# A change to a kernel

A Trainium2 kernel in raw Bass. Each change is traced through the code before it is run; then its result is given, and at the end why.

## The inputs

From the reference program:

~~~python
kernel_name = 'mk_decoder_postln_d1_seqx_r4_51a430'
~~~

The reference program's inputs, by name, type and shape:

~~~text
x: float32 [4, 1024, 256]
ctx_1024: float32 [4, 154, 256]
L0_attn_W_in: float32 [1024, 256]
L0_attn_conv_w: float32 [512, 1, 4]
L0_attn_conv_b: float32 [512]
L0_attn_W_x: float32 [33, 512]
L0_attn_A_log: float32 [512, 16]
L0_attn_D_param: float32 [512]
L0_attn_W_dt: float32 [512, 1]
L0_attn_b_dt: float32 [512]
L0_attn_W_out: float32 [256, 512]
L0_xattn_Wq: float32 [256, 16, 16]
L0_xattn_Wk: float32 [256, 16, 16]
L0_xattn_Wv: float32 [256, 16, 16]
L0_xattn_bq: float32 [16, 16]
L0_xattn_bk: float32 [16, 16]
L0_xattn_bv: float32 [16, 16]
L0_xattn_Wo: float32 [16, 16, 256]
L0_xattn_bo: float32 [256]
L0_ffn_gate_W: float32 [256, 4]
L0_ffn_gate_b: float32 [4]
L0_ffn_W1: float32 [4, 256, 256]
L0_ffn_b1: float32 [4, 256]
L0_ffn_g1: float32 [4, 256]
L0_ffn_be1: float32 [4, 256]
L0_ffn_W2: float32 [4, 256, 256]
L0_ffn_b2: float32 [4, 256]
L0_ffn_g2: float32 [4, 256]
L0_ffn_be2: float32 [4, 256]
~~~

## The kernel

This version passes the check below. Parts that the changes do not touch are left out, as marked.

~~~python
import concourse.bass as bass
from concourse import mybir
from contextlib import ExitStack
import math
import numpy as np
F32 = mybir.dt.float32
BF16 = mybir.dt.bfloat16
ALU = mybir.AluOpType
ACT = mybir.ActivationFunctionType
AX = mybir.AxisListType
P = 128
BATCH, L, DM = 4, 1024, 256
DI, NS, TAPS = 512, 16, 4
CT = DI // P
# ... lines 15 to 17 left out
TC = 256
HALO = TAPS - 1
CPB = L // TC
NCH = BATCH * CPB
CTT = TC // P
PARTS = 3
BC = 2 * NS
PROJ = PARTS * BC + 1
LN_EPS = 1e-5
PAR = {"A_log": (0, NS), "conv_w": (64, TAPS), "conv_b": (80, 1), "D": (84, 1), "W_dt": (88, 1), "b_dt": (92, 1)}
MASKS = 96
PAR_COLS = 98
NL = L // HALF
NH, HD, S = 16, 16, 154
BLK = 32
HG = P // BLK
G = NH // HG
# ... lines 35 to 38 left out
def mamba_block(nc, x, xT, w_in, w_x, w_out, par, ident_sb, ident, sel_bc, sel_p, bc_dram, x1, ahead, s_ahead, ps, early, late, shared,
                w, ctxT):
    with ExitStack() as ctx:
        def sb(name, shape, dt=F32):
            return ctx.enter_context(nc.sbuf_tensor(name, shape, dt))
        def sem(name):
            return ctx.enter_context(nc.semaphore(name))
# ... lines 46 to 51 stand in the diff
        USERS = [(n, h) for n in range(NS) for h in range(2)]
        EMIT = []
        for n in range(NS):
            if n in KEPT:
# ... lines 56 to 58 left out
        w_ssm, diag_w, xi, w_gate, xT_sb, w_x_sb = (early[n] for n in ("w_ssm", "diag_w", "xi", "w_gate", "xT", "w_x"))
        dt_sb, u_sb, c_bc = (early[n] for n in ("dt", "u", "c_bc"))
# ... lines 61 to 63 left out
        ones = sb("ones", [1, P])
# ... lines 65 to 70 left out
        xs = sb("xs", [P, 2, CT, TC])
        gate = sb("gate", [P, 2, CTT, DI])
        relu = sb("relu", [P, CT, TC])
# ... lines 74 to 86 left out
        yg = sb("yg", [P, CTT, DI])
        y_sb = sb("y_sb", [P, CTT, DI])
# ... lines 89 to 92 left out
        squares = relu[:, 0, :]
# ... lines 94 to 99 left out
        b_ps = [ps[:, k, :] for k in range(2)]
        bu_ps = [ps[:, 2 + k, :] for k in range(3)]
        y_ps = ps[:, 5:5 + CTT, :].rearrange("p a n -> p (a n)")
        w_ps = ps[:, 7, :]
        def col(name, j, k=0):
            first, per = PAR[name]
            return par_sb[:, first + j * per + k:first + j * per + k + 1]
        s_in_w = sem("s_in_w")
        s_ident = sem("s_ident")
        s_xi = sem("s_xi")
        s_xic = sem("s_xic")
        s_halo = sem("s_halo")
        s_v = sem("s_v")
# ... lines 113 to 118 stand in the diff
        s_cb = [[sem(f"s_cb{q}{h}") for h in range(2)] for q in range(2)]
        s_x1 = [sem(f"s_x1{q}") for q in range(2)]
        s_cst = sem("s_cst")
        s_par = sem("s_par")
        s_in = sem("s_in")
        s_xc = sem("s_xc")
        s_zc = sem("s_zc")
# ... lines 126 to 132 left out
        s_abs = sem("s_abs")
        s_sp = sem("s_sp")
        s_dt = sem("s_dt")
        s_u = sem("s_u")
# ... lines 137 to 160 left out
        s_ones = sem("s_ones")
# ... lines 162 to 169 left out
        def at(i, per, more=0):
            b, r = i
            return r * per + more if b is None else b * (CPB * per) + (r * per + more)
# ... lines 173 to 178 left out
        def bu_bank(i, n, h):
            return bu_ps[at(i, len(USERS), USERS.index((n, h))) % 3]
# ... lines 181 to 187 left out
        def is_first(i):
            return i[0] is None and i[1] == 0
# ... lines 190 to 200 left out
        def _(sp):
# ... lines 202 to 208 left out
            def load_c(k):
# ... lines 210 to 214 left out
                if not is_first(k):
# ... lines 216 to 223 left out
            def turn(i, prepare, finish, settle):
                k = shift(i, 1)
                if i[0] is not None or i[1] + 2 < NCH:
                    sp.wait_ge(s_in, at(i, 4, 4))
# ... lines 228 to 234 left out
                if i[1] == NCH - 2:
                    sp.wait_ge(s_in, 4 * NCH)
# ... lines 237 to 255 left out
            for dst, src in ahead:
                sp.dma_start(dst, src).then_inc(s_ahead, 16)
# ... lines 258 to 264 left out
        def _(pe):
            def in_proj(k, pair):
                q = k[1] % 2
                if pair == 0:
                    pe.wait_ge(s_xT[q], loads(k))
                    if not is_first(k):
                        pe.wait_ge(s_abs, at(k, 2 * CT, 0))
                        pe.wait_ge(s_r, at(k, CTT, 0))
                else:
                    pe.wait_ge(s_xic, at(k, 2, 1))
# ... lines 275 to 279 left out
                last.then_inc(s_xi, 1)
            def conv(k, pair):
                first = k[1] % CPB == 0
                if pair == 0:
                    pe.wait_ge(s_xic, at(k, 2, 2))
                    if not first:
                        pe.wait_ge(s_halo, k[1] - k[1] // CPB)
                else:
                    pe.wait_ge(s_xc, at(k, CT, 2))
# ... lines 289 to 295 left out
                last.then_inc(s_in, 1)
            def z_tile(k, t):
                if t == 0:
                    pe.wait_ge(s_xc, at(k, CT, CT))
                else:
                    pe.wait_ge(s_zc, at(k, CTT, t))
# ... lines 302 to 304 left out
                last.then_inc(s_in, 1)
            def project(k):
                pe.wait_ge(s_silu, at(k, 1, 1))
                pe.wait_ge(s_zc, at(k, CTT, CTT))
# ... lines 309 to 316 left out
            def y_back(k, t):
                if t == 0:
                    more = k[0] is not None or k[1] + 2 < NCH
                    pe.wait_ge(s_y, at(k, 16, 48))
                    pe.wait_ge(s_abs, at(k, 2 * CT, 6 * CT) if more else 2 * CT * NCH)
# ... lines 322 to 355 left out
            def add_state(i, n):
                if n == 0:
                    pe.wait_ge(s_y, at(i, 16, 32))
                if n == SKIP_AT:
                    for t in range(CTT):
                        for j in range(CT):
                            nc.tensor.matmul(y_ps[:, t * DI + j * P:t * DI + (j + 1) * P],
                                             xs[:, i[1] % 2, j, t * P:(t + 1) * P], diag_D[:, j, :],
                                             start=False, stop=False, skip_group_check=True)
                pe.wait_ge(s_sc, at(i, NS, RING + n + 1))
                for t in range(CTT):
                    for j in range(CT):
                        last = nc.tensor.matmul(y_ps[:, t * DI + j * P:t * DI + (j + 1) * P],
                                                state_c[:, n % RING, j, t * P:(t + 1) * P], ident_sb[:, :],
                                                start=n == 0 and j == 0, stop=n == NS - 1, is_transpose=True,
                                                skip_group_check=True)
                last.then_inc(s_sum, 1)
            def context(u):
# ... lines 374 to 379 left out
                for t in range(TT // 2):
                    last = nc.tensor.matmul(w_ps[:, t * P:(t + 1) * P], stage[:, half * (TT // 2) + t, c * P:(c + 1) * P],
                                            ident_sb[:, :], start=t == 0, stop=True, is_transpose=True, skip_group_check=True)
                last.then_inc(s_xt, 1)
            def keys(h):
                if h == 0:
                    pe.wait_ge(s_ahead, len(ahead) * 16)
                    pe.wait_ge(s_ctx, 16)
                    pe.wait_ge(s_abs, 2 * CT * NCH)
                else:
                    pe.wait_ge(s_r, CTT * NCH)
                for e in range(2):
                    g = 2 * h + e
                    for c in range(KT):
                        last = nc.tensor.matmul(w_ps[:, e * TC:e * TC + S], w["wk"][:, c, g * P:(g + 1) * P], ctx_sb[:, c, :],
# ... lines 395 to 408 left out
            def values(rem):
                if not rem:
                    pe.wait_ge(s_ones, 1)
                    pe.wait_ge(s_xtc, NL * KT)
                    for c in range(KT):
                        nc.tensor.matmul(w_ps[:, :], ctx_sb[:, c, 0:SM], w["wv"][:, c, :], start=c == 0, stop=False)
                    nc.tensor.matmul(w_ps[:, :], ones[0:1, 0:SM], w["bv"][0:1, :], start=False, stop=True).then_inc(s_kv, 1)
                    return
                pe.wait_ge(s_kvc, 2)
                for j in range(HG):
                    dst = w_ps[BLK * j:BLK * j + SR, 0:P].rearrange("p (g c) -> p g c", c=BLK)
# ... lines 420 to 422 left out
                    last = nc.tensor.matmul(dst, ones[0:1, 0:SR], mine(w["bv"][0:1, :]), start=False, stop=True)
                last.then_inc(s_kv, 1)
            def round_max(r):
# ... lines 426 to 428 left out
                elif r < TOP - 1:
                    pe.wait_ge(s_max, r)
                elif r == TOP - 1:
# ... lines 432 to 434 left out
                elif r == TOP + 1:
                    pe.wait_ge(s_max, r)
                elif r == TOP + 2:
# ... lines 438 to 441 left out
                t, pair = r // 2, 2 * (r % 2)
                for m in range(2):
                    for j in range(HG):
                        rows = slice(BLK * j, BLK * (j + 1))
                        last = nc.tensor.matmul(ps[:, base + j, m * S:(m + 1) * S], qT[rows, pair + m, t * P:(t + 1) * P],
                                                kT[rows, pair + m, :], start=True, stop=True)
# ... lines 448 to 454 left out
            def turn(i, prepare, finish, settle):
# ... lines 456 to 472 left out
                for n in range(NS):
                    if n + 2 < NS:
                        b_row(i, n + 2)
                    elif prepare:
# ... lines 477 to 479 left out
                    elif finish:
                        add_state(last, NS + n - LAG)
                    for place, what in work:
                        if place == n:
# ... lines 484 to 489 stand in the diff
                for e in range(2):
                    j = 2 * pair + e
                    for c in range(KT):
# ... lines 493 to 508 stand in the diff
                last = nc.tensor.matmul(w_ps[0:PROJ, 0:TC], w_x_sb[:, j, :], xs[:, 0, j, :], start=j == 0, stop=j == CT - 1)
            last.then_inc(s_proj, 1)
            pe.wait_ge(s_projc, 1)
            nc.tensor.matmul(bu_ps[2][:, 0:TC], sel_p_sb[:, :], proj[:, 0, :], start=True, stop=True)
            nc.tensor.matmul(y_ps[:, 0:TC], sel_p_sb[:, :], proj[:, 0, :], start=True, stop=True).then_inc(s_step, 1)
            pe.wait_ge(s_gate_w, 16)
            pe.wait_ge(s_projc, 2)
            for t, dst in ((0, w_ps[:, :]), (1, y_ps[:, DI:2 * DI])):
                for c in range(KT):
                    last = nc.tensor.matmul(dst, xT_sb[:, 0, c, t * P:(t + 1) * P], w_gate[:, c, :],
                                            start=c == 0, stop=c == KT - 1)
                last.then_inc(s_in, 1)
# ... lines 521 to 526 stand in the diff
            turns(pe, turn)
            last = (None, NCH - 1)
            add_state(last, NS - 3)
            round_max(0)
# ... lines 531 to 549 left out
        def _(act):
            def take_xi(k, pair):
                if pair == 0 and k[1]:
                    act.wait_ge(s_in, at(k, 4, -2))
                    if k[1] % CPB:
                        nc.scalar.activation(xi[:, :, 0:HALO], xi[:, :, TC:TC + HALO], ACT.Copy).then_inc(s_halo, 1)
                        act.wait_ge(s_halo, k[1] - k[1] // CPB)
                act.wait_ge(s_xi, at(k, 2, pair + 1))
                nc.scalar.activation(xi[:, 2 * pair:2 * pair + 2, HALO:HALO + TC],
                                     w_ps[:, :].rearrange("p (j n) -> p j n", j=2), ACT.Copy).then_inc(s_xic, 1)
            def take_conv(k, h):
                act.wait_ge(s_in, at(k, 4, h + 1))
                if h == 0 and (k[0] is not None or k[1] >= 2):
                    act.wait_ge(s_sum, at(k, NS, RING + 2 - 2 * NS))
                for e in range(2):
                    j = 2 * h + e
                    nc.scalar.activation(xs[:, k[1] % 2, j, :], w_ps[:, e * TC:(e + 1) * TC], ACT.Identity,
                                         bias=col("conv_b", j)).then_inc(s_xc, 1)
            def take_z(k):
                act.wait_ge(s_in, at(k, 4, 3))
                nc.scalar.activation(zc[:, :], w_ps[:, :], ACT.Copy).then_inc(s_zc, 1)
            def silus(k):
                q = k[1] % 2
                nc.scalar.preload_act_table_set("silu_and_others")
                act.wait_ge(s_xc, at(k, CT, CT))
                nc.scalar.activation(xs[:, q, :, :], xs[:, q, :, :], ACT.Silu).then_inc(s_silu, 1)
                act.wait_ge(s_in, at(k, 4, 2 + CTT))
                act.wait_ge(s_y, at(k, 16, 16))
                nc.scalar.activation(gate[:, q, 1, :], w_ps[:, :], ACT.Silu).then_inc(s_zc, 1)
                if k[1] == 1:
                    nc.scalar.activation(gate[:, 0, :, :], gate[:, 0, :, :], ACT.Silu).then_inc(s_gate, 1)
                act.wait_ge(s_zc, at(k, CTT, 1))
                nc.scalar.activation(gate[:, q, 0, :], zc[:, :], ACT.Silu).then_inc(s_gate, 1)
                nc.scalar.preload_act_table_set("natural_log_exp_and_others")
            def copies(k):
                act.wait_ge(s_proj, at(k, 1, 1))
                nc.scalar.activation(proj[:, k[1] % 2, :], w_ps[0:PROJ, 0:TC], ACT.Copy).then_inc(s_projc, 1)
                nc.scalar.activation(lead[:, :], w_ps[0:PARTS * BC, 0:TC], ACT.Identity,
                                     scale=par_sb[0:PARTS * BC, MASKS:MASKS + 1]).then_inc(s_projc, 1)
            def first_decay(k):
                act.wait_ge(s_arg, at(k, 1, 1))
                nc.scalar.activation(first_dA[:, k[1] % 2, :, :], first_dA[:, k[1] % 2, :, :], ACT.Exp).then_inc(s_dA, 1)
            def next_lead(k):
                act.wait_ge(s_split, at(k, 2, 1))
                nc.scalar.activation(lead[:, :], rest[:, :], ACT.Identity,
                                     scale=par_sb[0:PARTS * BC, MASKS + 1:MASKS + 2]).then_inc(s_lead, 1)
            def terms(k, j):
                if j == 0:
                    act.wait_ge(s_step, at(k, 1, 1))
                nc.scalar.activation(dt_sb[:, k[1] % 2, j, :], w_ps[:, 0:TC], ACT.Abs,
                                     scale=col("W_dt", j), bias=col("b_dt", j)).then_inc(s_abs, 1)
                nc.scalar.activation(relu[:, j, :], w_ps[:, 0:TC], ACT.Relu,
                                     scale=col("W_dt", j), bias=col("b_dt", j)).then_inc(s_abs, 1)
            def softplus(k):
                d = dt_sb[:, k[1] % 2, :, :]
                act.wait_ge(s_abs, at(k, 2 * CT, 2 * CT))
                nc.scalar.activation(d, d, ACT.Exp, scale=-1.0).then_inc(s_sp, 1)
                act.wait_ge(s_sp, at(k, 2, 1))
                nc.scalar.activation(d, d, ACT.Ln, bias=1.0).then_inc(s_sp, 1)
            def take_y_back(k, t):
                act.wait_ge(s_yb, at(k, CTT, t + 1))
                nc.scalar.activation(y_sb[:, t, :], w_ps[:, :], ACT.Copy).then_inc(s_yc, 1)
            def take_sum(k, t):
                act.wait_ge(s_out, at(k, CTT, t + 1))
                nc.scalar.activation(res[:, k[1] % 2, t, :], w_ps[:, 0:DM], ACT.Copy,
                                     accum_out=total[:, t:t + 1]).then_inc(s_r, 1)
            def spreads(k):
                act.wait_ge(s_mv, at(k, 1, 1))
                for t in range(CTT):
                    if k[1] or t:
                        act.wait_ge(s_st, at(k, CTT, t))
                    nc.scalar.activation(squares, res[:, k[1] % 2, t, :], ACT.Square, bias=mean[:, t:t + 1],
                                         accum_out=spread[:, t:t + 1]).then_inc(s_st, 1)
            def normalise(k):
                act.wait_ge(s_nw, at(k, 6, 6))
                for t in range(CTT):
                    tile = res[:, k[1] % 2, t, :]
                    nc.scalar.activation(tile, tile, ACT.Identity, scale=rstd[:, t:t + 1],
                                         bias=shift_sb[:, t:t + 1]).then_inc(s_norm, 1)
            def guess(k):
                act.wait_ge(s_nw, at(k, 6, 1))
                nc.scalar.activation(lnv[:, :], var[:, :], ACT.Ln).then_inc(s_ln, 1)
                act.wait_ge(s_ln, at(k, 2, 1))
                nc.scalar.activation(rstd[:, :], lnv[:, :], ACT.Exp, scale=-0.5).then_inc(s_ln, 1)
# ... lines 634 to 645 stand in the diff
                    psum_decay(i, n - 1)
            def psum_decay(i, n):
                for h in range(2):
                    act.wait_ge(s_scan, bu_free(i, n, h))
                    bank = bu_bank(i, n, h)[:, :].rearrange("p (j n) -> p j n", j=2)
                    nc.scalar.activation(bank[:, :, 0], zeros[:, :], ACT.Copy)
                    for e in range(2):
                        j = 2 * h + e
                        nc.scalar.activation(bank[:, e, 1:], dt_sb[:, i[1] % 2, j, 1:], ACT.Exp,
                                             scale=negA[:, j * NS + n:j * NS + n + 1]).then_inc(s_decay, 1)
            def take_context(u):
                half, c = u // KT, u % KT
                act.wait_ge(s_xt, u + 1)
                nc.scalar.activation(x1T[:, c, half * HALF:(half + 1) * HALF], w_ps[:, :], ACT.Copy).then_inc(s_xtc, 1)
            def take_keys(h):
# ... lines 661 to 664 left out
                for e in range(2):
                    g = 2 * h + e
                    nc.scalar.activation(kT[:, g, :], w_ps[:, e * TC:e * TC + S], ACT.Identity,
                                         bias=w["bqk"][:, G + g:G + g + 1]).then_inc(s_kp, 1)
            def spare_keys():
                act.wait_ge(s_kp, G)
                act.wait_ge(s_clear, 1)
                for j in range(HG):
                    rows = slice(BLK * j, BLK * (j + 1))
                    nc.scalar.activation(kTr[rows, :, BLK * j:BLK * j + SR], kT[rows, :, SM:S], ACT.Copy).then_inc(s_kvc, 1)
            def take_values(rem):
                act.wait_ge(s_kv, 3 if rem else 2)
                if not rem:
                    nc.scalar.activation(v_sb[:, :, :].rearrange("p h c -> p (h c)"), w_ps[:, :], ACT.Copy).then_inc(s_kvc, 2)
                    return
                act.wait_ge(s_clear, 2)
                for j in range(HG):
                    rows = slice(BLK * j, BLK * j + SR)
                    nc.scalar.activation(v_rem[rows, :, BLK * j:BLK * (j + 1)],
                                         w_ps[rows, 0:P].rearrange("p (g c) -> p g c", c=BLK), ACT.Copy).then_inc(s_kvc, 1)
            def take_query(v):
# ... lines 686 to 690 left out
                nc.scalar.activation(qT[:, g, half * HALF:(half + 1) * HALF], ps[:, 7 if v < G + 3 else 4, :], ACT.Identity,
                                     scale=HD ** -0.5, bias=w["bqk"][:, g:g + 1]).then_inc(s_qc, 1)
            def turn(i, prepare, finish, settle):
# ... lines 694 to 697 left out
                if prepare:
                    work += [(3, lambda: take_xi(k, 0)), (4, lambda: take_xi(k, 1)), (5, lambda: take_conv(k, 0)), (7, lambda: take_conv(k, 1)), (8, lambda: take_z(k)),
                             (10, lambda: silus(k)), (11, lambda: copies(k)),
                             (12, lambda: terms(k, 0)), (12, lambda: terms(k, 1)), (12, lambda: terms(k, 2)),
                             (12, lambda: terms(k, 3)), (12, lambda: softplus(k)),
# ... lines 703 to 712 left out
                if i[1] == NCH - 1:
                    work += [(4, lambda: take_keys(1)), (5, lambda: take_context(0)), (5, lambda: take_context(1)),
                             (6, lambda: take_context(2)), (7, lambda: take_context(3)), (8, lambda: take_values(False)),
                             (9, lambda: take_values(True))]
                    work += [(10 + max(v - 1, 0), lambda v=v: take_query(v)) for v in range(G + 1)]
# ... lines 718 to 726 stand in the diff
            act.wait_ge(s_par_in, 16)
            nc.scalar.activation(negA[:, :], par_sb[:, 0:CT * NS], ACT.Exp).then_inc(s_par, 1)
            first, last = (None, 0), (None, NCH - 1)
            nc.scalar.preload_act_table_set("silu_and_others")
            for pair in range(2):
# ... lines 732 to 753 stand in the diff
            for t in range(CTT):
                take_sum(shift(last, -1), t)
            take_query(G + 1)
# ... lines 757 to 769 left out
        def _(pool):
            def make_dt(k):
                q = k[1] % 2
                pool.wait_ge(s_sp, at(k, 2, 2))
                nc.gpsimd.tensor_tensor(dt_sb[:, q, :, :], dt_sb[:, q, :, :], relu[:, :, :], ALU.add).then_inc(s_dt, 1)
            def make_u(k):
                q = k[1] % 2
                pool.wait_ge(s_dt, at(k, 1, 1))
                nc.gpsimd.tensor_tensor(u_sb[:, q, :, :], dt_sb[:, q, :, :], xs[:, q, :, :], ALU.mult).then_inc(s_u, 1)
            def first_arg(k):
# ... lines 780 to 782 left out
                pool.wait_ge(s_dt, at(k, 1, 1))
                nc.gpsimd.tensor_tensor(first_dA[:, q, :, :], dt_sb[:, q, :, 0].unsqueeze(1).to_broadcast([P, NS, CT]),
                                        negA[:, :].rearrange("p (j n) -> p n j", n=NS), ALU.mult).then_inc(s_arg, 1)
            def injections(k, first, last):
                if k[1] % CPB == 0:
                    pool.sem_inc(s_inj, 1)
                    return
                if first == 0:
                    pool.wait_ge(s_dA, at(k, 1, 1))
                pool.wait_ge(s_carry, at(k, NS, last - NS))
                nc.gpsimd.tensor_tensor(inject[:, first:last, :], first_dA[:, k[1] % 2, first:last, :],
                                        carry[:, first:last, :], ALU.mult).then_inc(s_inj, 1)
# ... lines 795 to 803 left out
            def variance(k):
                pool.wait_ge(s_norm, at(k, CTT, CTT))
                pool.wait_ge(s_st, at(k, CTT, CTT))
                nc.gpsimd.tensor_scalar(var[:, :], spread[:, :], 1.0 / DM, LN_EPS, ALU.mult, ALU.add).then_inc(s_nw, 1)
# ... lines 808 to 811 left out
            def newton(k):
# ... lines 813 to 817 left out
                nc.gpsimd.tensor_scalar(newt[:, :], newt[:, :], -0.5, 1.5, ALU.mult, ALU.add).then_inc(s_nw, 1)
# ... lines 819 to 822 left out
            def product_b(i, n):
                c, later = OFF.index(n), i[1] % CPB
                if c == 0:
                    pool.wait_ge(s_u, at(i, 1, 1))
# ... lines 827 to 829 left out
                elif not is_first(i):
                    pool.wait_ge(s_scan, scanned(shift(i, -1), OFF[c - 2], 1))
                tile = ub_tile(i, n)
                nc.gpsimd.tensor_tensor(tile, u_sb[:, i[1] % 2, :, :], b_bc[:, c, :].unsqueeze(1).to_broadcast([P, CT, TC]),
                                        ALU.mult).then_inc(s_ub, 1 if later else 2)
                if later:
# ... lines 836 to 838 left out
                    nc.gpsimd.tensor_tensor(tile[:, :, 0], tile[:, :, 0], inject[:, n, :], ALU.add).then_inc(s_ub, 1)
            def clear(tile):
                nc.gpsimd.memset(tile[:, :, :], 0.0).then_inc(s_clear, 1)
            def turn(i, prepare, finish, settle):
# ... lines 843 to 856 left out
                for n in range(NS):
# ... lines 858 to 860 left out
                    pool.wait_ge(s_sum, at(i, NS, n + 1))
                    nc.gpsimd.tensor_tensor(state_c[:, n % RING, :, :], state[:, n % RING, :, :],
                                            c_bc[:, q, n, :].unsqueeze(1).to_broadcast([P, CT, TC]),
                                            ALU.mult).then_inc(s_sc, 1)
# ... lines 865 to 875 stand in the diff
            product_b(first, OFF[0])
            turns(pool, turn)
            clear(neg[1])
            for k in (shift(last, -1), last):
# ... lines 880 to 883 left out
        def _(dve):
            def take_y(k):
# ... lines 886 to 888 left out
                if not is_first(k):
                    dve.wait_ge(s_yb, at(k, CTT, 0))
                nc.vector.tensor_tensor(yg[:, :, :], y_ps[:, :].rearrange("p (t n) -> p t n", t=CTT), gate[:, q, :, :],
                                        ALU.mult).then_inc(s_y, 16)
            def make_bu(i, n, h):
# ... lines 894 to 900 stand in the diff
                dve.wait_ge(s_scan, bu_free(i, n, h))
                nc.vector.tensor_tensor(bu_bank(i, n, h)[:, :].rearrange("p (j n) -> p j n", j=2),
                                        u_sb[:, i[1] % 2, 2 * h:2 * h + 2, :],
                                        b_ps[n % 2][:, 0:TC].unsqueeze(1).to_broadcast([P, 2, TC]),
                                        ALU.mult).then_inc(s_bu, 1 if i[1] % CPB else 2)
            def add_carry(i, n, h):
# ... lines 907 to 911 left out
                elif m == 2 * (NS - RING):
# ... lines 913 to 915 left out
                nc.vector.tensor_tensor(begin, begin, inject[:, n, 2 * h:2 * h + 2], ALU.add).then_inc(s_bu, 1)
            def scans(i, n, h):
                if h == 0:
                    dve.wait_ge(s_sc, at(i, NS, n + 1))
                pair = slice(2 * h, 2 * h + 2)
                flat = lambda tile: tile[:, pair, :].rearrange("p j n -> p (j n)")
# ... lines 922 to 929 left out
                nc.vector.tensor_tensor_scan(state[:, n % RING, pair, :].rearrange("p j n -> p (j n)"), a, b,
                                             0.0, ALU.mult, ALU.add).then_inc(s_scan, 1)
            def step(i, n, prepare, between):
                make_bu(i, n, 1)
# ... lines 934 to 937 left out
                if n + 1 < NS:
                    make_bu(i, n + 1, 0)
                elif prepare:
                    make_bu(shift(i, 1), 0, 0)
# ... lines 942 to 945 left out
                elif prepare:
# ... lines 947 to 971 left out
            dve.sem_inc(s_bu, 8)
            dve.sem_inc(s_sc, RING)
            dve.wait_ge(s_par_in, 16)
            dve.wait_ge(s_ident, 16)
            for j in range(CT):
                for tap in range(TAPS - 1, -1, -1):
                    nc.vector.tensor_scalar(diag_w[:, tap, j, :], ident_sb[:, :], col("conv_w", j, tap), None,
                                            ALU.mult).then_inc(s_wc, 1)
            dve.wait_ge(s_par, 1)
            nc.vector.tensor_scalar(negA[:, :], negA[:, :], -1.0, None, ALU.mult).then_inc(s_par, 1)
# ... lines 982 to 987 stand in the diff
            nc.vector.tensor_scalar(lead[:, :], rest[:, :], par_sb[0:PARTS * BC, MASKS + 1:MASKS + 2], None,
                                    ALU.mult).then_inc(s_lead, 1)
            dve.wait_ge(s_step, 1)
            for j in range(CT):
                nc.vector.tensor_scalar(relu[:, j, :], y_ps[:, 0:TC], col("W_dt", j), col("b_dt", j),
# ... lines 993 to 1006 stand in the diff
            take_y(last)
            for r in range(2, TOP + 1):
                round_max(r)
# ... lines 1010 to 1013 left out
def attn_ffn_block(nc, x1, ctxT, ident_sb, w, w1, w2, ps, late, shared, bo, g2, be2, bias_rows, before, out):
    U = G * NL
    NT = TT // TG
    with ExitStack() as ctx:
        def sb(name, shape, dt=F32):
            return ctx.enter_context(nc.sbuf_tensor(name, shape, dt))
        def sem(name):
            return ctx.enter_context(nc.semaphore(name))
# ... lines 1022 to 1139 left out
        def _(sp):
# ... lines 1141 to 1175 left out
        def _(pe):
            def transposes(src, bank, done):
                for u in range(NL * KT):
# ... lines 1179 to 1183 left out
                    last.then_inc(done, 1)
# ... lines 1185 to 1217 left out
            def round_max(b, r, base, free):
# ... lines 1219 to 1224 left out
                t, pair = r // 2, 2 * (r % 2)
                if r % HB < 2:
                    pe.wait_ge(s_qc, b * U + (r // HB) * G + pair + 2)
# ... lines 1228 to 1245 left out
            def turn(b, more, tail):
                def scores(u):
                    g, half = u // NL, u % NL
                    tokens = slice(half * HALF, (half + 1) * HALF)
                    def pair(i):
# ... lines 1251 to 1256 left out
                    if u == 0:
# ... lines 1258 to 1260 left out
                        pair(0).then_inc(s_s2, 1)
# ... lines 1262 to 1264 left out
                        pair(1).then_inc(s_s2, 2)
                    else:
                        pe.wait_ge(s_exp, b * 3 * U + 3 * (u - 1) + 2)
                        pair(0)
                        pair(1).then_inc(s_s2, 2)
                        rest().then_inc(s_s2, 1)
                def values(u):
# ... lines 1272 to 1277 left out
                    for j in range(HG):
                        last = nc.tensor.matmul(ps[BLK * j:BLK * (j + 1), 5 + u % 2, :], v_sb[:, HG * g + j, :],
                                                pT[:, HG * (u % 2) + j, :], start=False, stop=True,
                                                skip_group_check=True)
# ... lines 1282 to 1314 left out
                def gate():
# ... lines 1316 to 1344 left out
                for n in range(NT):
# ... lines 1346 to 1358 left out
                    for i in range(TG):
                        t = n * TG + i
                        pe.wait_ge(s_pre, b * 2 * TT + (TT + t + 1))
                        for e in range(E):
# ... lines 1363 to 1365 left out
                            for k in range(KT):
                                last = nc.tensor.matmul(dst, hT[:, e * KT + k, i * P:(i + 1) * P],
                                                        w2_sb[:, e * KT + k, :], start=False, stop=k == KT - 1,
                                                        skip_group_check=True)
# ... lines 1370 to 1389 left out
        def _(act):
            def copy_transposed(b, dst, bank, ready, done):
                for u in range(NL * KT):
                    half, k = u // KT, u % KT
                    act.wait_ge(ready, b * TRB + u + 1)
                    nc.scalar.activation(dst[:, k, half * HALF:(half + 1) * HALF], ps[:, bank + u, :],
                                         ACT.Copy).then_inc(done, 1)
            def query(b, u):
                half, g = u // G, u % G
                act.wait_ge(s_q, b * U + u + 1)
                nc.scalar.activation(qT[:, g, half * HALF:(half + 1) * HALF], ps[:, 4 + g, :], ACT.Identity,
                                     scale=HD ** -0.5, bias=bqk_sb[:, g:g + 1]).then_inc(s_qc, 1)
            def final_guess(b):
                act.wait_ge(s_fnw, 5 * b + 1)
                nc.scalar.activation(flnv[:, :], fvar[:, :], ACT.Ln).then_inc(s_fln, 1)
                act.wait_ge(s_fln, 2 * b + 1)
                nc.scalar.activation(frstd[:, :], flnv[:, :], ACT.Exp, scale=-0.5).then_inc(s_fln, 1)
            def guess(b, n):
                cols = STB if n else TT
                act.wait_ge(s_nw, b * NWB + (5 * n + 1))
                nc.scalar.activation(lnv[:, 0:cols], var[:, 0:cols], ACT.Ln).then_inc(s_ln, 1)
                act.wait_ge(s_ln, b * LNB + (2 * n + 1))
                nc.scalar.activation(rstd[:, 0:cols], lnv[:, 0:cols], ACT.Exp, scale=-0.5).then_inc(s_ln, 1)
            def gate_exp(b):
                act.wait_ge(s_gd, b * GDB + 5)
                nc.scalar.activation(wgt[:, :, :], wgt[:, :, :], ACT.Exp).then_inc(s_ge, 1)
            def weigh_tile(b, n, i, pairs):
                if i == 0 and 0 in pairs:
                    act.wait_ge(s_shift, b * NT + (n + 1))
                for e in pairs:
                    c = i * E + e
                    tile = big[:, n, i, e * DM:(e + 1) * DM]
                    last = nc.scalar.activation(tile, tile, ACT.Identity, scale=scale2[:, n, c:c + 1],
                                                 bias=shift2[:, n, c:c + 1])
                if E - 1 in pairs:
                    last.then_inc(s_n2, 1)
            def turn(b, more, tail):
                def exps(u):
                    if u >= 2:
                        act.wait_ge(s_pv, b * U + u - 1)
                    for i in range(2):
                        act.wait_ge(s_s2, b * 3 * U + 3 * u + i + 1)
                        nc.scalar.activation(pT[:, HG * (u % 2) + 2 * i:HG * (u % 2) + 2 * i + 2, :],
                                             ps[:, 2 * i:2 * i + 2, :], ACT.Exp).then_inc(s_exp, 1)
                    act.wait_ge(s_s2, b * 3 * U + 3 * u + 3)
                    nc.scalar.activation(pT_rem[:, u % 2, :], ps[:, 4 + 3 * (u % 2), :], ACT.Exp).then_inc(s_exp, 1)
                def preset(t):
# ... lines 1437 to 1442 left out
                    nc.scalar.activation(ps[:, 2 * (t % 2):2 * (t % 2) + 2, :],
                                         biases[:, t // TT, :].rearrange("p (a n) -> p a n", a=2),
                                         ACT.Copy).then_inc(s_pre, 1)
# ... lines 1446 to 1468 left out
                for t in range(TT):
                    act.wait_ge(s_l1, b * TT + t + 1)
                    nc.scalar.activation(big[:, t // TG, t % TG, :].rearrange("p (a n) -> p a n", a=2),
                                         ps[:, 2 * (t % 2):2 * (t % 2) + 2, :], ACT.Copy).then_inc(s_l1c, 1)
# ... lines 1473 to 1477 left out
                def evict(t):
                    act.wait_ge(s_l2, b * TT + t + 1)
                    nc.scalar.activation(big[:, t // TG, t % TG, :].rearrange("p (a n) -> p a n", a=2),
                                         ps[:, 2 * (t % 2):2 * (t % 2) + 2, :], ACT.Copy).then_inc(s_l2c, 1)
                for n in range(NT):
                    for c in range(E * KT):
# ... lines 1484 to 1487 left out
                        nc.scalar.activation(hT[:, c, :], ps[:, 4 + m % 3, :], ACT.Relu, scale=lnp_sb[:, c:c + 1],
                                             bias=lnp_sb[:, E * KT + c:E * KT + c + 1]).then_inc(s_hc, 1)
# ... lines 1490 to 1512 left out
                if not more:
# ... lines 1514 to 1519 left out
                    for t in range(TG):
                        nc.scalar.activation(acc[:, t, :], sum_bank(t), ACT.Identity, scale=frstd[:, t:t + 1],
                                             bias=fshift[:, t:t + 1]).then_inc(s_fact, 1)
# ... lines 1523 to 1525 left out
        def _(pool):
            def residual(b):
                pool.wait_ge(s_x, b * 16 + 16)
                nc.gpsimd.tensor_tensor(xa[:, :, :], xa[:, :, :], bo_sb[:, :].unsqueeze(1).to_broadcast([P, TT, DM]),
                                        ALU.add).then_inc(s_xb, 1)
# ... lines 1531 to 1553 left out
        def _(dve):
# ... lines 1555 to 1712 left out
            def turn(b, more, tail):
# ... lines 1714 to 1718 left out
                def bias(count):
# ... lines 1720 to 1860 left out
def decoder_block(nc, x, xT, w_in, w_x, w_out, par, ident, sel_bc, sel_p, ctxT, wq, wk, wv, wo, bo, bqk, bv,
# ... lines 1862 to 1865 left out
    with ExitStack() as ctx:
# ... lines 1867 to 1870 left out
        ps = ctx.enter_context(nc.psum_tensor("ps", [P, 8, HALF], F32))
        def area(name, size):
            return ctx.enter_context(nc.sbuf_tensor(name, [P, size], F32))
        def views(whole, *shapes):
            made, first = [], 0
# ... lines 1876 to 1917 left out
    before = np.tri(E, k=-1, dtype=np.float32).reshape(E * E)
# ... lines 1919 to 1967 left out
~~~

## The check

Each version is built for the chip and then run in the instruction-level simulator with its race detector on. The run must end, and the outputs must be finite and agree with the reference within bounds. A version can fail by a data race, a semaphore race, a deadlock, NaN or inf, wrong values, a read of memory that it has not written, or a refusal by the build. The simulator fills memory that was never written with NaN and refuses most reads of bytes that still belong to an earlier tile.

## Change 1, to the kernel above

~~~diff
--- before.py
+++ after.py
@@ -46,6 +46,7 @@
         RING = 4
         LAG = 3
         SKIP_AT = 4
+        WARM = 10
         OFF, APART = (2, 5, 8), 3
         KEPT = [n for n in range(NS) if n not in OFF]
         NO, NK = len(OFF), len(KEPT)
@@ -113,6 +114,10 @@
         s_gate_w = sem("s_gate_w")
         s_par_in = sem("s_par_in")
         s_wc = sem("s_wc")
+        s_cv = sem("s_cv")
+        s_sph = sem("s_sph")
+        s_dth = sem("s_dth")
+        s_uh = sem("s_uh")
         s_const = sem("s_const")
         s_xT = [sem(f"s_xT{q}") for q in range(2)]
         s_res = [sem(f"s_res{q}") for q in range(2)]
@@ -484,6 +489,9 @@
                             what()
             pe.sem_inc(s_r, 2 * CTT)
             first = (None, 0)
+            pe.wait_ge(s_ones, 1)
+            for _ in range(WARM):
+                nc.tensor.matmul(w_ps[:, 0:P], ones[0:1, :], ones[0:1, :], start=True, stop=True)
             pe.wait_ge(s_in_w, 16)
             pe.wait_ge(s_xT[0], 16)
             for pair in range(2):
@@ -493,16 +501,14 @@
                         last = nc.tensor.matmul(bu_ps[pair][:, e * TC:(e + 1) * TC], w_ssm[:, c, j * P:(j + 1) * P],
                                                 xT_sb[:, 0, c, :], start=c == 0, stop=c == KT - 1)
                 last.then_inc(s_xi, 1)
-            pe.wait_ge(s_wc, TAPS * CT)
-            for pair in range(2):
-                pe.wait_ge(s_xic, pair + 1)
-                for e in range(2):
-                    j = 2 * pair + e
-                    for back in range(TAPS):
-                        last = nc.tensor.matmul(b_ps[pair][:, e * TC + back:(e + 1) * TC], diag_w[:, TAPS - 1 - back, j, :],
-                                                xi[:, j, HALO:HALO + TC - back], start=back == 0, stop=back == TAPS - 1,
-                                                skip_group_check=True)
-                last.then_inc(s_in, 1)
+            pe.wait_ge(s_wc, TAPS * 2)
+            pe.wait_ge(s_xic, 1)
+            for j in range(2):
+                for back in range(TAPS):
+                    last = nc.tensor.matmul(b_ps[0][:, j * TC + back:(j + 1) * TC], diag_w[:, TAPS - 1 - back, j, :],
+                                            xi[:, j, HALO:HALO + TC - back], start=back == 0, stop=back == TAPS - 1,
+                                            skip_group_check=True)
+            last.then_inc(s_in, 2)
             pe.wait_ge(s_const, 4 * 16)
             for j in range(CT):
                 pe.wait_ge(s_xc, j + 1)
@@ -521,6 +527,7 @@
                 if t == 0:
                     b_row(first, 0)
                     b_row(first, 1)
+            pe.wait_ge(s_wc, TAPS * CT)
             pe.wait_ge(s_par, 2 + CT)
             pe.wait_ge(s_v, CT)
             pe.wait_ge(s_zc, CTT)
@@ -634,12 +641,17 @@
             def step(i, n):
                 act.wait_ge(s_scan, at(i, 2 * NS, 2 * n + 2))
                 if n == 0:
-                    act.wait_ge(s_dt, at(i, 1, 1))
+                    if is_first(i):
+                        act.wait_ge(s_dth, 1)
+                    else:
+                        act.wait_ge(s_dt, at(i, 1, 1))
                 if n >= RING or not is_first(i):
                     nc.scalar.activation(carry[:, (n - RING) % NS, :], state[:, n % RING, :, TC - 1],
                                          ACT.Copy).then_inc(s_carry, 1)
                 if n in KEPT:
                     for j in range(CT):
+                        if is_first(i) and n == 0 and j == 2:
+                            act.wait_ge(s_dt, 1)
                         nc.scalar.activation(decay_tile(i, n)[:, j, 1:], dt_sb[:, i[1] % 2, j, 1:], ACT.Exp,
                                              scale=negA[:, j * NS + n:j * NS + n + 1]).then_inc(s_decay, 1)
                 if n - 1 in OFF:
@@ -718,9 +730,15 @@
                     work += [(15, lambda: spare_keys())]
                 for n in range(NS):
                     step(i, n)
+                    if n == 0 and is_first(i):
+                        first_gate()
                     for place, what in work:
                         if place == n:
                             what()
+            def first_gate():
+                for t, src in ((0, w_ps[:, :]), (1, y_ps[:, DI:2 * DI])):
+                    act.wait_ge(s_in, CTT + t + 1)
+                    nc.scalar.activation(gate[:, 0, t, :], src, ACT.Copy).then_inc(s_zc, 1)
             act.sem_inc(s_scan, RING * 2)
             act.wait_ge(s_zero, 1)
             act.sem_inc(s_y, 32)
@@ -732,22 +750,28 @@
                 act.wait_ge(s_xi, pair + 1)
                 nc.scalar.activation(xi[:, 2 * pair:2 * pair + 2, HALO:HALO + TC],
                                      bu_ps[pair][:, :].rearrange("p (j n) -> p j n", j=2), ACT.Copy).then_inc(s_xic, 1)
-            for j in range(CT):
-                act.wait_ge(s_in, j // 2 + 1)
-                nc.scalar.activation(xs[:, 0, j, :], b_ps[j // 2][:, (j % 2) * TC:(j % 2 + 1) * TC], ACT.Silu,
+            act.wait_ge(s_in, 2)
+            for j in range(2):
+                nc.scalar.activation(xs[:, 0, j, :], b_ps[0][:, j * TC:(j + 1) * TC], ACT.Silu,
                                      bias=col("conv_b", j)).then_inc(s_xc, 1)
+            for j in range(2, CT):
+                act.wait_ge(s_cv, TAPS * (j - 1))
+                nc.scalar.activation(xs[:, 0, j, :], xs[:, 0, j, :], ACT.Silu).then_inc(s_xc, 1)
             act.sem_inc(s_silu, 1)
             nc.scalar.preload_act_table_set("natural_log_exp_and_others")
             copies(first)
             act.wait_ge(s_step, 1)
-            for j in range(CT):
-                nc.scalar.activation(dt_sb[:, 0, j, :], bu_ps[2][:, 0:TC], ACT.Abs,
-                                     scale=col("W_dt", j), bias=col("b_dt", j)).then_inc(s_abs, 1)
+            for h in range(2):
+                for j in (2 * h, 2 * h + 1):
+                    nc.scalar.activation(dt_sb[:, 0, j, :], bu_ps[2][:, 0:TC], ACT.Abs,
+                                         scale=col("W_dt", j), bias=col("b_dt", j)).then_inc(s_abs, 1)
+                d = dt_sb[:, 0, 2 * h:2 * h + 2, :]
+                act.wait_ge(s_abs, 2 * h + 2)
+                nc.scalar.activation(d, d, ACT.Exp, scale=-1.0).then_inc(s_sph, 1)
+                act.wait_ge(s_sph, 2 * h + 1)
+                nc.scalar.activation(d, d, ACT.Ln, bias=1.0).then_inc(s_sph, 1)
             act.sem_inc(s_abs, CT)
-            softplus(first)
-            for t, src in ((0, w_ps[:, :]), (1, y_ps[:, DI:2 * DI])):
-                act.wait_ge(s_in, CTT + t + 1)
-                nc.scalar.activation(gate[:, 0, t, :], src, ACT.Copy).then_inc(s_zc, 1)
+            act.sem_inc(s_sp, 2)
             act.sem_inc(s_dA, 1)
             act.wait_ge(s_par, 2)
             turns(act, turn)
@@ -865,11 +889,11 @@
                     for place, what in work:
                         if place == n:
                             what()
+            nc.gpsimd.memset(ones[:, :], 1.0).then_inc(s_ones, 1)
             nc.gpsimd.memset(zeros[:, :], 0.0)
             nc.gpsimd.memset(decay[:, :, :, 0], 0.0).then_inc(s_zero, 1)
             pool.sem_inc(s_sum, RING)
             pool.sem_inc(s_norm, CTT)
-            nc.gpsimd.memset(ones[:, :], 1.0).then_inc(s_ones, 1)
             first, last = (None, 0), (None, NCH - 1)
             pool.sem_inc(s_arg, 1)
             injections(first, 0, NS - RING)
@@ -894,7 +918,9 @@
                 if n in OFF:
                     return
                 m = 2 * n + h
-                if m == 0:
+                if is_first(i) and m == 0:
+                    dve.wait_ge(s_uh, 1)
+                elif m == 0 or is_first(i) and m == 1:
                     dve.wait_ge(s_u, at(i, 1, 1))
                 if h == 0:
                     dve.wait_ge(s_b, at(i, NK, rank(n) + 1))
@@ -982,6 +1008,16 @@
             for j in range(CT):
                 nc.vector.tensor_scalar(diag_D[:, j, :], ident_sb[:, :], col("D", j), None, ALU.mult).then_inc(s_par, 1)
             first, last = (None, 0), (None, NCH - 1)
+            dve.wait_ge(s_xi, 2)
+            for j in range(2, CT):
+                src, done = bu_ps[1][:, (j - 2) * TC:(j - 1) * TC], TAPS * (j - 2)
+                nc.vector.tensor_scalar(xs[:, 0, j, :], src, col("conv_w", j, TAPS - 1), col("conv_b", j),
+                                        ALU.mult, ALU.add).then_inc(s_cv, 1)
+                for back in range(1, TAPS):
+                    dve.wait_ge(s_cv, done + back)
+                    nc.vector.scalar_tensor_tensor(out=xs[:, 0, j, back:], in0=src[:, 0:TC - back],
+                                                   scalar=col("conv_w", j, TAPS - 1 - back), in1=xs[:, 0, j, back:],
+                                                   op0=ALU.mult, op1=ALU.add).then_inc(s_cv, 1)
             dve.wait_ge(s_projc, 2)
             nc.vector.tensor_tensor(rest[:, :], proj[0:PARTS * BC, 0, :], lead[:, :], ALU.subtract).then_inc(s_split, 1)
             dve.wait_ge(s_split, 1)
@@ -993,14 +1029,17 @@
                                         ALU.mult, ALU.add).then_inc(s_v, 1)
             dve.wait_ge(s_lead, 1)
             nc.vector.tensor_tensor(parts[:, 0, :], rest[:, :], lead[:, :], ALU.subtract).then_inc(s_split, 1)
-            dve.wait_ge(s_v, CT)
-            dve.wait_ge(s_sp, 2)
-            d = dt_sb[:, 0, :, :]
-            nc.vector.scalar_tensor_tensor(out=d, in0=relu[:, :, :], scalar=0.0, in1=d, op0=ALU.max,
-                                           op1=ALU.add).then_inc(s_dt, 1)
-            dve.wait_ge(s_dt, 1)
-            nc.vector.tensor_tensor(u_sb[:, 0, :, :], d, xs[:, 0, :, :], ALU.mult).then_inc(s_u, 1)
-            make_bu(first, 0, 0)
+            for h, dt_done, u_done in ((0, s_dth, s_uh), (1, s_dt, s_u)):
+                pair = slice(2 * h, 2 * h + 2)
+                d = dt_sb[:, 0, pair, :]
+                dve.wait_ge(s_v, 2 * h + 2)
+                dve.wait_ge(s_sph, 2 * h + 2)
+                nc.vector.scalar_tensor_tensor(out=d, in0=relu[:, pair, :], scalar=0.0, in1=d, op0=ALU.max,
+                                               op1=ALU.add).then_inc(dt_done, 1)
+                dve.wait_ge(dt_done, 1)
+                nc.vector.tensor_tensor(u_sb[:, 0, pair, :], d, xs[:, 0, pair, :], ALU.mult).then_inc(u_done, 1)
+                if h == 0:
+                    make_bu(first, 0, 0)
             turns(dve, turn)
             round_max(0)
             round_max(1)
~~~

### Trace

1. The diff, hunk by hunk.
- Constant `WARM = 10`; new semaphores `s_cv`, `s_sph`, `s_dth`, `s_uh`.
- PE: waits `s_ones` 1, then ten matmuls of `ones` into `w_ps[:, 0:P]` (bank 7).
- PE: first conv only for j = 0, 1 into `b_ps[0]` (bank 0); waits `s_wc` 8 and `s_xic` 1; `s_in` += 2.
- PE: `s_wc` 16 waited before the turns.
- ACT `step`: first chunk waits `s_dth` 1 at n = 0, `s_dt` 1 at j = 2.
- ACT: gate copies (banks 7 and 6) move into `first_gate`, after `step(first, 0)`.
- ACT prologue: Silu from bank 0 for j = 0, 1, in place on `xs` for j = 2, 3; softplus split in halves on `s_sph`; `s_sp` += 2 by hand.
- Pool: `ones` memset moves first.
- DVE `make_bu`: `s_uh` at m = 0, `s_u` at m = 1 of the first chunk.
- DVE: conv for j = 2, 3 out of `bu_ps[1]` (bank 3) into `xs[:, 0, j]`.
- DVE: dt and u made in halves; `make_bu(first, 0, 0)` moves between the halves.

2. Banks: `b_ps` = 0, 1; `bu_ps` = 2, 3, 4; `y_ps` = 5, 6; `w_ps` = 7.

3. Warm-up. `ones` is [1, 128] fp32, memset before `s_ones` 1, which PE waits. K = 1, M = 128, N = 128 fits bank 7. Each has `start=True`, and the next write of bank 7, the projection, has `start=j == 0`. Nothing reads bank 7 before `s_proj` 1, and the Trainium skill, page "PSUM — Partial Sum Buffer", states that matmuls complete in program order, so the projection lands after the warm-up.

4. PE conv, j = 0, 1. `s_wc` counts four taps per j, so 8 covers `diag_w` for j = 0, 1. `s_xic` 1 covers `xi[:, 0:2]`. j = 1, back = 0 clears bank 0's bits after j = 0 has finished, and overwrites columns 256..511. `s_in` reaches 2 in one step; ACT waits 2; z tiles give 3 and 4 as before. `pe.wait_ge(s_wc, TAPS * CT)` covers later convs.

5. Removed wait: `pe.wait_ge(s_xic, 2)` for pair 1. Bank 3 is written by PE in-proj pair 1, whose last matmul raises `s_xi` to 2. Readers of bank 3 now:
- ACT, pair = 1: `act.wait_ge(s_xi, pair + 1)`, then the Copy of `bu_ps[pair][:, :]` into `xi[:, 2:4, ...]`, then `s_xic` 2.
- DVE: `dve.wait_ge(s_xi, 2)`, then `tensor_scalar(xs[:, 0, j, :], src, ...)` with `src = bu_ps[1][:, 0:256]` for j = 2, three further reads, then `bu_ps[1][:, 256:512]` for j = 3.

6. Does anything order these two readers? DVE's earlier waits are `s_par_in` 16, `s_ident` 16 and `s_par` 1; the last is ACT's Exp on `negA`, issued before the copies. DVE never waits `s_xic`. ACT's first wait on DVE's conv is `act.wait_ge(s_cv, TAPS * (j - 1))`, two Silus after the pair-1 copy. Both engines are therefore released by the same `s_xi` = 2 and read bank 3 on all 128 partitions with no semaphore between them. The Trainium skill, page "PSUM — Partial Sum Buffer", states that two engines on one bank and quadrant at once collide, ScalarE read against VectorE read included, on the same bytes or disjoint columns. The missing order holds on every schedule: a PSUM bank conflict on bank 3, brought in by the new lines.

7. DVE conv values. j = 2: `done` = 0; `s_cv` 1 after the tap-3 product plus bias, waits 1, 2, 3 before back = 1, 2, 3, ending at 4. j = 3: `done` = 4; waits 5, 6, 7, ending at 8. ACT waits 4 and 8. Column t receives weight `TAPS - 1 - back` times input t − back, the same sum as the PE form. One tensor input is PSUM, the other SBUF, and the scalars are fp32 in `par_sb`, covered by `s_par_in`. `s_xc` still counts 1..4 in j order for the projection. Counts and values agree.

8. Softplus halves. h = 0: Abs j = 0, 1 give `s_abs` 2; Exp gives `s_sph` 1; Ln gives 2. h = 1: `s_abs` 4; `s_sph` 3, 4. `act.sem_inc(s_abs, CT)` brings 8 = 2·CT, as later chunks count. It is issued after `act.wait_ge(s_abs, 4)`, so it cannot meet that wait early. `act.sem_inc(s_sp, 2)` keeps the offset; Pool's `make_dt` for chunk 1 waits 4.

9. DVE halves. h = 0 waits `s_v` 2, `s_sph` 2, writes dt j = 0, 1 (`s_dth` 1), u j = 0, 1 (`s_uh` 1). h = 1 waits `s_v` 4, `s_sph` 4, gives `s_dt` 1 and `s_u` 1. `xs` j = 2, 3 is final through `s_xc` 4 → projection → `s_step` 1, which DVE waits. ACT's decay Exp for j = 0, 1 follows `s_dth` 1, j = 2 follows `s_dt` 1.

10. Moved `make_bu(first, 0, 0)`. It writes `bu_bank(first, 0, 0)` = `bu_ps[0 % 3]` = bank 2, last read by ACT's pair-0 copy (`s_xic` 1 → conv → `s_xc` → `s_step`). ACT's h = 1 Abs reads bank 4 meanwhile, a different bank. It reads `b_ps[0]` after `s_b` 1; the body of `b_row` is left out, and it follows the projection on PE, which waited `s_xc` 2 for ACT's reads of bank 0. m = 1 writes bank 3 after `s_u` 1; m = 2 writes bank 4, after h = 1 waited `s_sph` 4, past the last Abs.

11. `first_gate`. PE waits `s_zc` 2 before its turns. ACT reaches it after `step(first, 0)`, which needs `s_scan` 2 (preset to 8), `s_dth`, `s_dt`. DVE's h = 1 sits behind `make_bu(first, 0, 0)`, needing `s_b` 1 from `b_row(first, 0)`, which PE issues before the `s_zc` wait. `s_in` 3 and 4 also come before it. No cycle in the printed lines. Bank 6 is overwritten by `add_state` only inside the turns, behind `s_zc` 2.

12. Pool reorder: `ones` first, `s_zero` still on the `decay` memset; no count changes.

13. Weighing. Counts, values and liveness hold in steps 3, 4 and 7 to 12. The one fault is step 6: ACT's copy and DVE's conv both read PSUM bank 3 on `s_xi` = 2 with nothing between them. It lies in the prologue, before any other new access of risk. The forecast is a data race, as a bank conflict; a pass would need the detector to let read against read through.

Verdict before the run: it fails with a data race (chance of passing: 20 in 100).

### Result

The version failed with a data race.

~~~text
PsumBankConflict: PSUM bank conflict (core 0): Activation READ(ps) and the earlier DVE READ(ps) both use PSUM bank 3, partitions 0-31, and nothing orders them: the earlier instruction is DVE instruction #22 and engine Activation is only synchronized with DVE instructions through #0.
Prior Instruction I-8895 : DVE TensorScalarPtr wait:S[s_xi]>=2 out=[dt.float32@xs_set+512:[[2048, 128], [1, 256]]] in=[dt.float32@ps_set+1536:[[4096, 128], [1, 256]], dt.float32@par_sb_set+75:[[98, 128], [1, 1]], dt.float32@par_sb_set+82:[[98, 128], [1, 1]]] op0=AluOpType.mult reverse0=False op1=AluOpType.add reverse1=False apply_transpose=False is_tensor_scalar_addr=False is_scalar_tensor_tensor=False is_tensor_tensor_scan=False negate_second_output=False  update:S[s_cv]++1
Current Instruction I-4558 : ACT Activation wait:S[s_xi]>=2 out=[dt.float32@weights_set+5641:[[6544, 128], [259, 2], [1, 256]]] in=[dt.float32@ps_set+1536:[[4096, 128], [1, 512]], 0, 1, 0] func=ActivationFunctionType.Copy  update:S[s_xic]++1
~~~

## Trying a fix

Step 6 already found it. "Activation READ(ps)" is ACT's pair-1 Copy, `I-4558`, and "DVE READ(ps)" is the first `tensor_scalar` of the new conv, `I-8895`. Both wait `s_xi` >= 2 and read bank 3. DVE must instead wait for `s_xic` 2, which that Copy raises on completion.

~~~diff
--- before.py
+++ after.py
@@ -1009,5 +1009,5 @@
                 nc.vector.tensor_scalar(diag_D[:, j, :], ident_sb[:, :], col("D", j), None, ALU.mult).then_inc(s_par, 1)
             first, last = (None, 0), (None, NCH - 1)
-            dve.wait_ge(s_xi, 2)
+            dve.wait_ge(s_xic, 2)
             for j in range(2, CT):
                 src, done = bu_ps[1][:, (j - 2) * TC:(j - 1) * TC], TAPS * (j - 2)
~~~

`s_xic` 2 comes from the pair-1 Copy, which itself waited `s_xi` 2, so DVE reads bank 3 after both ACT's read and PE's writes. The Copy needs nothing from the DVE conv, so no cycle arises. The next increment of `s_xic` follows on ACT behind its `s_cv` waits, hence after this wait. The same chain orders the pair-1 Copy before the halo copy of chunk 1. The risk left is a second fault in the halved softplus, `first_gate` or left-out lines. Chance of passing: 84 in 100.

The patched version passed the check.

The run confirms that `dve.wait_ge(s_xic, 2)` closes the bank 3 conflict and that no further fault shows in the simulator; the patched version was not run on a chip. It cures the fault: the DVE conv starts once ACT's pair-1 Copy has completed. It gives up the overlap of that Copy with the conv and keeps the rest of the change.

## Why change 1 failed

The deciding rule is in the message and on the Trainium skill's page "PSUM — Partial Sum Buffer": two engines may not use one bank and quadrant at once, reads against reads included. The page reports status 1004 and mostly wrong data for colliding readers, so on a chip the values read would be at risk whenever the two overlap. In the original kernel the copy was the bank's only reader at that point.

The trace in hindsight. The forecast was right, and step 6 decided it. The result settles the doubt left in step 13: the detector does not let read against read through in PSUM. Steps 10 and 11 rested partly on the left-out body of `b_row`. The patched version keeps those places unchanged and passed, so the simulator found no fault there. The trace named no second fault, and none showed.

To carry over. When a change adds a reader of a PSUM result on another engine, list every engine that touches that bank between its write and its next write, and find an order, by one wait or a chain of them, between each two engines that share a quadrant of it. Two readers on different engines released by the same semaphore value are unordered unless something else orders them, and they can collide even though neither writes.
